# A change to a kernel

A Trainium2 kernel in raw Bass. Each change is traced through the code before it is run; then its result is given, and at the end why.

## The inputs

From the reference program:

~~~python
kernel_name = 'mk_seq_preln_d1_jaxref_r8_f2b9a6'
_drawn_inputs = setup_inputs
def setup_inputs(seed: int=0):
    np.random.seed(seed)
    _w = jnp.asarray
    def _L0_attn_setup():
        import jax, jax.numpy as jnp
        import numpy as np
        D_MODEL = 256
        N_HEADS = 16
        N_KV = 4
        GROUP = N_HEADS // N_KV
        D_K = D_MODEL // N_HEADS
        D_V = D_MODEL // N_KV
        THETA = 10000.0
        Q_DIM = N_HEADS * D_K
        K_DIM = N_KV * D_K
        V_DIM = N_KV * D_V
        def _apply_rope(t, sin, cos):
            half = t.shape[-1] // 2
            x1, x2 = (t[..., :half], t[..., half:])
            rot = jnp.concatenate([-x2, x1], axis=-1)
            return t * cos + rot * sin
        key = jax.random.key(seed)
        k1, k2, k3 = jax.random.split(key, 3)
        x = jax.random.normal(k1, (2, 256, D_MODEL), dtype=jnp.float32)
        W_attn = jax.random.normal(k2, (D_MODEL, Q_DIM + K_DIM + V_DIM), dtype=jnp.float32) * 0.02
        W_out = jax.random.normal(k3, (N_HEADS * D_V, D_MODEL), dtype=jnp.float32) * 0.02
        b_out = jnp.zeros((D_MODEL,), dtype=jnp.float32)
        return {'x': x, 'W_attn': W_attn, 'W_out': W_out, 'b_out': b_out}
    _L0_attn_in = _L0_attn_setup()
    def _L0_ffn_setup():
        import jax, jax.numpy as jnp
        import numpy as np
        EPS = 1e-08
        def _quantize(w):
            gamma = jnp.mean(jnp.abs(w))
            return jnp.clip(jnp.round(w / (gamma + EPS)), -1.0, 1.0)
        def _bitlinear(x, w):
            return jnp.matmul(x, _quantize(w).T)
        key = jax.random.key(seed)
        k1, k2, k3, k4 = jax.random.split(key, 4)
        d, h = (256, 704)
        x = jax.random.normal(k1, (4, 256, d), dtype=jnp.float32)
        w1 = jax.random.normal(k2, (h, d), dtype=jnp.float32)
        w2 = jax.random.normal(k3, (h, d), dtype=jnp.float32)
        w3 = jax.random.normal(k4, (d, h), dtype=jnp.float32)
        return {'x': x, 'w1': w1, 'w2': w2, 'w3': w3}
    _L0_ffn_in = _L0_ffn_setup()
    _d = {'L0_attn_x': _L0_attn_in['x'], 'L0_attn_W_attn': _L0_attn_in['W_attn'], 'L0_attn_W_out': _L0_attn_in['W_out'], 'L0_attn_b_out': _L0_attn_in['b_out'], 'L0_ffn_w1': _L0_ffn_in['w1'], 'L0_ffn_w2': _L0_ffn_in['w2'], 'L0_ffn_w3': _L0_ffn_in['w3']}
    _x0 = _d['L0_attn_x']
    _d['L0_attn_x'] = jax.random.normal(jax.random.fold_in(jax.random.key(seed), 1), (1, 2048, 256), dtype=_x0.dtype)
    del _x0
    return _d
def setup_inputs(seed=0):
    import zlib
    import numpy as np
    out = dict(_drawn_inputs(seed))
    spreads = {'L0_attn_b_out': (0.0, 0.304)}
    factors = {'L0_attn_W_attn': 6.77, 'L0_attn_W_out': 7.555}
    for name, (base, spread) in spreads.items():
        noise = np.random.default_rng([zlib.crc32(name.encode()), seed]).standard_normal(out[name].shape)
        drawn = base * np.exp(spread * noise) if base else spread * noise
        out[name] = jnp.asarray(drawn.astype(out[name].dtype))
    for name, factor in factors.items():
        out[name] = (out[name] * factor).astype(out[name].dtype)
    return out
~~~

## The kernel

This version passes the check below. Parts that the changes do not touch are left out, as marked.

~~~python
import concourse.bass as bass
from concourse import mybir
from contextlib import ExitStack
import numpy as np
fp32 = mybir.dt.float32
bf16 = mybir.dt.bfloat16
fp16 = mybir.dt.float16
u32 = mybir.dt.uint32
ALU = mybir.AluOpType
ACT = mybir.ActivationFunctionType
AX = mybir.AxisListType
L, D = 2048, 256
NH, NKV, DK, DV = 16, 4, 16, 64
HF = DK // 2
FF = 704
P = 128
NT = L // P
NC = L // 512
DC = D // P
NB = NH * NC
STEPS = NT // 2
KROWS = 6 * DK
MROW = KROWS
QROWS = KROWS + 4
SHIFT = 8.3125
VW = 130
POOLW = 736
FCH = [(i * P, min(P, FF - i * P)) for i in range((FF + P - 1) // P)]
OC = NH * DV // P
AHEAD = 14
LASTW = 512
ROUNDED = (3, 5)
NR = NC * 3
PSLOTS = 6
TERMS = [(0, 0), (0, 1), (1, 0), (1, 1), (0, 2), (2, 0)]
def layer(nc, x, w_qkv, w_out, b_out, w1t, w2t, w3t, cos_t, sin_t, ksin_t, ident, out):
    q_parts = nc.dram_tensor("q_parts", (3, NH, 2, HF, L), bf16, kind="Internal").ap()
    k_parts = nc.dram_tensor("k_parts", (3, NKV * DK, L), bf16, kind="Internal").ap()
    ctx = ExitStack()
    with ctx:
        def sb(name, shape, dt):
            return ctx.enter_context(nc.sbuf_tensor(name, shape, dt))
        def sem(name):
            return ctx.enter_context(nc.semaphore(name))
        QC = sb("QC", [P, NB, 512], bf16)
        KA = sb("KA", [P, NKV * L], bf16)
        VP = sb("VP", [P, NT, NKV, VW], fp16)
        PF = sb("PF", [P, 4, 1024], fp32)
        PR = sb("PR", [P, 4, 1024], fp16)
        PH = sb("PH", [P, 2, 1024], fp16)
        MX = sb("MX", [P, 4, 4], fp32)
        NM = sb("NM", [P, 4], fp32)
        R1 = sb("R1", [P, 4], fp32)
        MP = sb("MP", [P, 4, 4], bf16)
        EV = sb("EV", [P, 4, 129], fp32)
        CS = sb("CS", [P, 4, DV], fp32)
        RR = sb("RR", [P, 4], fp32)
        XS = sb("XS", [P, NT, D], fp32)
        WO = sb("WO", [P, 2, OC, D], fp16)
        WT = sb("WT", [P, 2 * DC * FF + len(FCH) * D], fp16)
        W1Q = WT[:, 0:DC * FF].rearrange("p (c n) -> p c n", c=DC)
        W2Q = WT[:, DC * FF:2 * DC * FF].rearrange("p (c n) -> p c n", c=DC)
        W3Q = WT[:, 2 * DC * FF:].rearrange("p (c n) -> p c n", c=len(FCH))
        PT = sb("PT", [P, PSLOTS, 3, 512], bf16)
        XNT = sb("XNT", [P, DC, L], fp32)
        ID = sb("ID", [P, P], fp32)
        IDB = sb("IDB", [P, P], bf16)
        IDH = sb("IDH", [P, P], fp16)
        ONES = sb("ONES", [P, P], fp32)
        BO = sb("BO", [P, D], fp32)
        ST = sb("ST", [P, NT, 6], fp32)
        MV = sb("MV", [P, NT, 2], fp32)
        RS = sb("RS", [P, 6, NT], fp32)
        WS = sb("WS", [P, 16], fp32)
        AM = sb("AM", [P, 2], fp32)
        YS = sb("YS", [P, 1], fp32)
        WC = sb("WC", [P, 8], fp32)
        SC = sb("SC", [P, 8], fp32)
        QCF = QC[:, :, :].rearrange("p b n -> p (b n)").bitcast(fp32)
        XN = PF[:, :, :].rearrange("p a b -> p (a b)").rearrange("p (t n) -> p t n", t=NT)
        VF = PF[:, :, :].rearrange("p a b -> p (a b)")
        COS = WO[:, :, :, :].rearrange("p w c n -> p (w c n)").bitcast(fp32)
        SIN = WT[:, 0:2 * L].bitcast(fp32)
        KSIN = QCF[:, 8192:10240]
        RT = QCF[:, 10240:15360].rearrange("p (s n) -> p s n", n=512)
        WQ = PR[:, :, :].rearrange("p a b -> p (a b)").bitcast(fp32)[:, 0:1280].rearrange("p (c n) -> p c n", c=DC)
        QF = QC[:, :, :].rearrange("p b n -> p (b n)").bitcast(fp16)\
            .rearrange("p (b w i e) -> p b w i e", b=NB, w=2, i=4)
        CT = KA[:, :].bitcast(fp16).rearrange("p (r i w c t) -> p r i w c t", r=2, i=2, w=2, c=OC)
        CTW = KA[:, :].bitcast(u32).rearrange("p (r i n) -> p r i n", r=2, i=2)
        WR = XNT[:, 1, :]
        X2 = PF[:, :, :].rearrange("p a b -> p (a b)").rearrange("p (t n) -> p t n", t=NT)
        T2H = PR[:, :, :].rearrange("p a b -> p (a b)").rearrange("p (c t) -> p c t", c=DC)
        T2L = XNT[:, 0, :].bitcast(fp16).rearrange("p (c t) -> p c t", c=DC)
        HP = QCF[:, 0:6144].bitcast(fp16).rearrange("p (r q f t) -> p r q f t", r=2, q=2, f=len(FCH))
        SG = QCF[:, 8192:9216].rearrange("p (r t) -> p r t", r=2)
        HD = QCF[:, 9216:11264].rearrange("p (r t) -> p r t", r=4)
        PHI = PF[:, :, :].rearrange("p a b -> p (a b)").bitcast(bf16)\
            .rearrange("p (a b two) -> p a b two", a=4, two=2)[:, :, :, 1]
        PTF = PT[:, :, :, :].rearrange("p a b c -> p (a b c)").bitcast(fp32)
        RW1, RW2, RW3 = PTF[:, 0:DC * FF], PTF[:, DC * FF:2 * DC * FF], \
            PTF[:, 2 * DC * FF:2 * DC * FF + len(FCH) * D]
        PS = ctx.enter_context(nc.psum_tensor("PS", [P, 8, 512], fp32))
        SCO = PS[:, 0:4, :]
        ACC = PS[:, 6:8, :].rearrange("p b (i n) -> p (b i) n", i=2)
        MT = PS[:, 4, :].bitcast(bf16)
        xin = [sem(f"xin{j}") for j in range(NC)]
        (wq_in, k_tab_in, q_tab_in, id_in, bo_in, wo_in) = map(sem, (
            "wq_in", "k_tab_in", "q_tab_in", "id_in", "bo_in", "wo_in"))
        rw_in = [sem(f"rw_in{i}") for i in range(3)]
        (ones_set, idb_set, cst_set) = map(sem, ("ones_set", "idb_set", "cst_set"))
        dch = sem("dch")
        (std_a, xn_ready, tr_ready, xnt_a, rw_zero) = map(sem, ("std_a", "xn_ready", "tr_ready", "xnt_a", "rw_zero"))
        (k_ready, q_ready, v_ready, v_sb, roped, hi_a, rem_p, mid_a, low_p) = map(sem, (
            "k_ready", "q_ready", "v_ready", "v_sb", "roped", "hi_a", "rem_p", "mid_a", "low_p"))
        parts_out = [sem(f"parts_out{i}") for i in range(PSLOTS)]
        q_in = [sem(f"q_in{j}") for j in range(NC + 1)]
        (k_in, k_ones, amax_d, aall_p, vscale, v_hi, vp_ready) = map(sem, (
            "k_in", "k_ones", "amax_d", "aall_p", "vscale", "v_hi", "vp_ready"))
        (wabs, wsum, wgam, w_tern) = map(sem, ("wabs", "wsum", "wgam", "w_tern"))
        s_ready = sem("s_ready")
        e_done = sem("e_done")
        x_ready = sem("x_ready")
        x_read = sem("x_read")
        nm_d = sem("nm_d")
        mt_ready = sem("mt_ready")
        m_rows = sem("m_rows")
        r_pool = sem("r_pool")
        r_dve = sem("r_dve")
        p_round = sem("p_round")
        pv_done = sem("pv_done")
        evac = sem("evac")
        rr_d = sem("rr_d")
        cs_p = sem("cs_p")
# ... lines 135 to 137 left out
        ctx_lo = sem("ctx_lo")
# ... lines 139 to 144 left out
        def kv_of(b):
            return b // (NB // NKV)
        def max_tiles(s):
            return [(1 if s < 1 else 2, (2 * s + AHEAD) % 16 + n) for n in range(2)]
        def high_part(s):
            return PH[:, ROUNDED.index(s) % 2, :] if s in ROUNDED else PHI[:, s % 4, :]
        def exponentials(eng, b, s):
            if s in ROUNDED:
                eng.wait_ge(p_round, len(ROUNDED) * b + ROUNDED.index(s) + 1)
            else:
                eng.wait_ge(e_done, 8 * b + s + 1)
        def rotated(i):
            return (None, i, 64) if i < NC else ((i - NC) % 2, (i - NC) // 2, P)
        def q_bank(j, half):
            return (6, 0, 2, 0)[j] + half
        def sent(i):
            before = [16 * (1 if n < NC else 3) for n in range(i % PSLOTS, i + 1, PSLOTS)]
            return parts_out[i % PSLOTS], sum(before)
        def v_part(h, at):
            return VP[:, h * NT // 2:(h + 1) * NT // 2, :, at:at + DV].rearrange("p t k e -> p (t k) e")
        def v_float(h):
            return VF[:, h * 2048:(h + 1) * 2048].rearrange("p (a e) -> p a e", e=DV)
        def context_half(eng, copy, done, words, m, i, hp):
            eng.wait_ge(ct_ready, m + 1)
            if m >= 2 and hp == 0:
                eng.wait_ge(y_ready, 2 * (m - 1))
            rows, banks = slice(64 * hp, 64 * hp + 64), PS[64 * i:64 * i + 64, 2 * hp:2 * hp + 2, :]
            if words:
                copy(CTW[rows, m % 2, i, :], banks.rearrange("p b n -> p (b n)").bitcast(u32)).then_inc(done, 1)
            else:
                copy(CT[rows, m % 2, i, :, :, :].rearrange("p w c t -> p (w c t)"),
                     banks.rearrange("p b n -> p (b n)").bitcast(fp16)).then_inc(done, 1)
        @block.sync
        def _(sp):
# ... lines 179 to 190 left out
            def send(i):
                half, j, _ = rotated(i)
                tok = slice(j * 512, (j + 1) * 512)
                sp.wait_ge(low_p, i + 1)
                if half is None:
                    sp.dma_start(k_parts[:, :, tok].rearrange("q r n -> r q n"), PT[0:64, i % PSLOTS, :, :]
                                 ).then_inc(parts_out[i % PSLOTS], 16)
                else:
                    for q in range(3):
                        sp.dma_start(q_parts[q, :, half, :, tok], PT[:, i % PSLOTS, q, :]
                                     ).then_inc(parts_out[i % PSLOTS], 16)
            def rows_of(g):
                return slice(DK * g, DK * (g + 1))
# ... lines 204 to 211 left out
            for j in range(NC):
                for i in range(NC + (2 * j + 1 if j else 0), min(NC + 2 * j + 3, NR)):
                    send(i)
                for i in (NC + 2 * j, NC + 2 * j + 1):
# ... lines 216 to 239 left out
        def _(pool):
# ... lines 241 to 246 left out
            def remainder(i):
                _, _, rows = rotated(i)
                pool.wait_ge(hi_a, i + 1)
                if i >= 3:
                    pool.wait_ge(low_p, i - 2)
                nc.gpsimd.tensor_tensor(RT[0:rows, 7 + i % 3, :], RT[0:rows, 4 + i % 3, :],
                                        PT[0:rows, i % PSLOTS, 0, :], ALU.subtract).then_inc(rem_p, 1)
            def low(i):
                _, _, rows = rotated(i)
                pool.wait_ge(mid_a, i + 1)
                nc.gpsimd.tensor_tensor(PT[0:rows, i % PSLOTS, 2, :], RT[0:rows, 7 + i % 3, :],
                                        PT[0:rows, i % PSLOTS, 1, :], ALU.subtract).then_inc(low_p, 1)
# ... lines 259 to 269 left out
            pool.wait_ge(rw_zero, 1)
            def pool_block(b, first=False, width=POOLW):
                for s in range(STEPS):
                    t = 8 * b + s
                    exponentials(pool, b, s)
                    if not (first and s < 4):
                        pool.wait_ge(pv_done, t - 3)
                    nc.gpsimd.tensor_tensor(PR[:, s % 4, 0:width], PF[:, s % 4, 0:width], high_part(s)[:, 0:width],
                                            ALU.subtract).then_inc(r_pool, 1)
                    if s == 3 and not first:
                        add_parts(b - 1)
            def add_parts(b):
                pool.wait_ge(evac, b + 1)
                nc.gpsimd.tensor_tensor(CS[:, :, :], EV[:, :, 0:DV], EV[:, :, DV + 1:129], ALU.add).then_inc(cs_p, 1)
            pool_block(0, first=True)
            with pool.Fori(1, NB - 2) as b:
                pool_block(b)
# ... lines 287 to 296 left out
        def _(act):
            def hi(i):
                _, _, rows = rotated(i)
                act.wait_ge(roped, i + 1)
                if i >= PSLOTS:
                    act.wait_ge(*sent(i - PSLOTS))
                nc.scalar.copy(PT[0:rows, i % PSLOTS, 0, :], RT[0:rows, 4 + i % 3, :]).then_inc(hi_a, 1)
            def mid(i):
                _, _, rows = rotated(i)
                act.wait_ge(rem_p, i + 1)
                nc.scalar.copy(PT[0:rows, i % PSLOTS, 1, :], RT[0:rows, 7 + i % 3, :]).then_inc(mid_a, 1)
            def v_out(n):
                act.wait_ge(v_ready, n + 1)
                nc.scalar.copy(VF[:, n * 512:(n + 1) * 512], PS[:, 6 + n % 2, :]).then_inc(v_sb, 1)
            def v_high(h):
                act.wait_ge(vscale, 1)
                nc.scalar.activation(v_part(h, 0), v_float(h), ACT.Copy, scale=SC[:, 5:6]).then_inc(v_hi, 1)
            def square_root(j, done):
                act.wait_ge(var_d, len(sqrts) + 1)
                nc.scalar.activation(RS[:, 1, 4 * j:4 * j + 4], RS[:, 0, 4 * j:4 * j + 4], ACT.Sqrt).then_inc(done, 1)
                sqrts.append(j)
# ... lines 318 to 334 left out
            def take_out(b):
                act.wait_ge(pv_done, 8 * b + 8)
                nc.scalar.copy(EV[:, :, :], ACC[:, :, 0:129]).then_inc(evac, 1)
            def max_rows(b):
                act.wait_ge(mt_ready, b + 1)
                nc.scalar.copy(QC[MROW:MROW + 4, bass.ds(b, 1), :].rearrange("p o n -> p (o n)"),
                               MT[MROW:MROW + 4, 0:512]).then_inc(m_rows, 1)
            def context_high(b):
                act.wait_ge(norm_d, b + 1)
                nc.scalar.copy(QF[:, bass.ds(b, 1), 0, :, :].rearrange("p o i e -> p (o i) e"),
                               CS[:, :, :]).then_inc(ctx_hi, 1)
            w_abs = (W1Q, W2Q, W3Q)
            def sum_abs(m):
                act.wait_ge(rw_in[m], 16 if m < 2 else 32)
                if m == 2:
                    act.wait_ge(rw_zero, 1)
                nc.scalar.activation(w_abs[m].rearrange("p c n -> p (c n)").bitcast(bf16), (RW1, RW2, RW3)[m],
                                     ACT.Abs, accum_out=WS[:, m:m + 1]).then_inc(wabs, 1)
            def act_block(b, first=False, ahead=2):
                for s in range(STEPS):
                    t = 8 * b + s
                    act.wait_ge(s_ready, t + 1)
                    if first and s in (0, 2):
                        act.wait_ge(vp_ready, 1 + s // 2)
                    if not (first and s < 4):
                        act.wait_ge(pv_done, t - 3)
                    nc.scalar.activation(PF[:, s % 4, :].rearrange("p (k n) -> p k n", k=2),
                                         SCO[:, 2 * (s % 2):2 * (s % 2) + 2, :], ACT.Exp).then_inc(e_done, 1)
                    if s in ROUNDED:
                        act.wait_ge(e_done, t + 1)
                        nc.scalar.copy(PH[:, ROUNDED.index(s) % 2, :], PF[:, s % 4, :]).then_inc(p_round, 1)
                    if s == 1 and not first:
                        take_out(b - 1)
                    if s == 6 and ahead >= 1:
                        max_rows(b + 1)
                    if s == 7 and not first:
                        context_high(b - 1)
                    if first and s in (3, 5, 7):
                        sum_abs((s - 3) // 2)
                    if s == 4 and ahead == 0:
                        act.wait_ge(wo_scale, 1)
                        nc.scalar.activation(WO[:, 0, :, :].rearrange("p c n -> p (c n)"), WR, ACT.Copy,
# ... lines 377 to 380 left out
            max_rows(0)
            act_block(0, first=True)
            with act.Fori(1, NB - 2) as b:
                act_block(b)
            act_block(NB - 2, ahead=1)
            act_block(NB - 1, ahead=0)
            take_out(NB - 1)
            def norm_high(j):
                for c in range(DC):
                    act.wait_ge(t2_ready, 2 * j + c + 1)
                    nc.scalar.copy(T2H[:, c, j * 512:(j + 1) * 512], PS[:, 6 + c, :]).then_inc(t2_hi, 1)
# ... lines 392 to 401 left out
            def hidden_hi(i):
                j, f = divmod(i, len(FCH))
                act.wait_ge(hid_d, i + 1)
                if j >= 2:
                    act.wait_ge(o_ready, 4 * (j - 1))
                rows = FCH[f][1]
                nc.scalar.copy(HP[0:rows, j % 2, 0, f, :], HD[0:rows, i % 4, :]).then_inc(hh_a, 1)
            NG = NC * len(FCH)
# ... lines 410 to 422 left out
        def _(dve):
            count = [0]
            def step(ins):
                ins.then_inc(dch, 1)
                count[0] += 1
                return count[0]
            def need(n):
                dve.wait_ge(dch, n)
            def rstd(j, std, n):
                r = [RS[:, k, 4 * j:4 * j + 4] for k in range(6)]
                nc.vector.tensor_scalar(r[0], MV[:, 4 * j:4 * j + 4, 1], 1e-5, None, ALU.add).then_inc(var_d, 1)
                dve.wait_ge(var_d, n)
                dve.wait_ge(std, j + 1)
                need(step(nc.vector.reciprocal(r[2], r[1])))
                need(step(nc.vector.tensor_tensor(r[3], r[2], r[2], ALU.mult)))
                need(step(nc.vector.tensor_tensor(r[4], r[3], r[0], ALU.mult)))
                need(step(nc.vector.tensor_scalar(r[3], r[4], -0.5, 1.5, ALU.mult, ALU.add)))
                need(step(nc.vector.tensor_tensor(r[5], r[2], r[3], ALU.mult)))
            def normalised(j, to, done):
                for n in range(4 * j, 4 * j + 4):
                    nc.vector.tensor_scalar(to[:, n, :], XS[:, n, :], MV[:, n, 0:1], RS[:, 5, n:n + 1],
                                            ALU.subtract, ALU.mult).then_inc(done, 1)
            def layer_norm(j):
                dve.wait_ge(xin[j], 16)
                for n in range(4 * j, 4 * j + 4):
                    at = step(nc.vector.bn_stats(ST[:, n, :], XS[:, n, :]))
                for n in range(4 * j, 4 * j + 4):
                    need(at - 3 + n - 4 * j)
                    last = step(nc.vector.bn_aggr(MV[:, n, :], ST[:, n, :]))
                need(last)
                rstd(j, std_a, j + 1)
                normalised(j, XN, xn_ready)
            def rope(i):
# ... lines 456 to 463 left out
                if half is None:
# ... lines 465 to 467 left out
                    need(step(nc.vector.tensor_tensor(RT[0:64, p2, :], kp[64:128, :], KSIN[64:128, tok], ALU.mult)))
                else:
                    dve.wait_ge(q_ready, j + 1)
                    qa, qb = PS[:, q_bank(j, half), :], PS[:, q_bank(j, 1 - half), :]
                    step(nc.vector.tensor_tensor(RT[:, p1, :], qa, COS[:, tok], ALU.mult))
                    need(step(nc.vector.tensor_tensor(RT[:, p2, :], qb, SIN[:, tok], ALU.mult)))
                nc.vector.tensor_tensor(RT[0:rows, 4 + i % 3, :], RT[0:rows, p1, :], RT[0:rows, p2, :],
                                        ALU.subtract if half == 0 else ALU.add).then_inc(roped, 1)
            layer_norm(0)
            dve.wait_ge(id_in, 16)
# ... lines 478 to 487 left out
            def largest_v(h):
                dve.wait_ge(v_sb, NC * (h + 1))
                return nc.vector.tensor_reduce(AM[:, h:h + 1], VF[:, h * 2048:(h + 1) * 2048], AX.X, ALU.max,
                                               apply_absolute_value=True)
# ... lines 492 to 494 left out
            def maximum(b, u):
                dve.wait_ge(x_ready, 16 * b + u + 1)
                if u == 0 and not (isinstance(b, int) and b == 0):
                    dve.wait_ge(nm_d, 5 * b - 4)
                nc.vector.tensor_reduce(MX[:, u // 4, u % 4:u % 4 + 1], PS[:, 4 + u % 2, :], AX.X,
                                        ALU.max).then_inc(x_read, 1)
            def split_max(b, k):
                if k == 0:
                    dve.wait_ge(x_read, 16 * b + 16)
                    ins = nc.vector.tensor_reduce(NM[:, :], MX[:, :, :], AX.X, ALU.max, negate=True)
                else:
                    dve.wait_ge(nm_d, 5 * b + k)
                    ins = (None,
                           lambda: nc.vector.tensor_copy(MP[:, :, 0], NM[:, :]),
                           lambda: nc.vector.tensor_tensor(R1[:, :], NM[:, :], MP[:, :, 0], ALU.subtract),
                           lambda: nc.vector.tensor_copy(MP[:, :, 1], R1[:, :]),
                           lambda: nc.vector.tensor_tensor(MP[:, :, 2], R1[:, :], MP[:, :, 1], ALU.subtract))[k]()
                ins.then_inc(nm_d, 1)
            def normalise(b, k):
                if k == 0:
                    dve.wait_ge(evac, b + 1)
                    nc.vector.reciprocal(RR[:, :], EV[:, :, DV]).then_inc(rr_d, 1)
                else:
                    dve.wait_ge(rr_d, b + 1)
                    dve.wait_ge(cs_p, b + 1)
                    rr = RR[:, :].rearrange("p (i o) -> p i o", o=1).to_broadcast([P, 4, DV])
                    nc.vector.tensor_tensor(CS[:, :, :], CS[:, :, :], rr, ALU.mult).then_inc(norm_d, 1)
            def context_low(b):
                dve.wait_ge(ctx_hi, b + 1)
                at = QF[:, bass.ds(b, 1), :, :, :]
                nc.vector.tensor_tensor(at[:, :, 1, :, :].rearrange("p o i e -> p (o i) e"), CS[:, :, :],
                                        at[:, :, 0, :, :].rearrange("p o i e -> p (o i) e"),
                                        ALU.subtract).then_inc(ctx_lo, 1)
            def ternary(i, k):
                raw, q = ((RW1, W1Q), (RW2, W2Q), (RW3, W3Q))[i]
                if k == 0:
                    need(step(nc.vector.tensor_scalar(raw, raw, WS[:, 12 + i:13 + i], -1.0, ALU.mult, ALU.max)))
                elif k == 1:
                    need(step(nc.vector.tensor_scalar(raw, raw, 1.0, 12582912.0, ALU.min, ALU.add)))
                else:
                    nc.vector.tensor_scalar(q.rearrange("p c n -> p (c n)"), raw, -12582912.0, None,
                                            ALU.add).then_inc(w_tern, 1)
            def weights(at):
                if at == 2:
                    dve.wait_ge(wsum, 1)
                    need(step(nc.vector.tensor_scalar(WS[:, 8:11], PS[:, 4, 256:259], 1.0 / (D * FF), 1e-8,
                                                      ALU.mult, ALU.add)))
                    nc.vector.reciprocal(WS[:, 12:15], WS[:, 8:11]).then_inc(wgam, 1)
                    dve.wait_ge(wgam, 1)
                if at in (4, 5):
                    dve.wait_ge(wo_in, 16)
                    need(step(nc.vector.tensor_reduce(AM[:, at - 4:at - 3], WR[:, (at - 4) * 1024:(at - 3) * 1024], AX.X,
                                                      ALU.max, apply_absolute_value=True)))
                if at == 5:
                    nc.vector.tensor_reduce(WC[:, 0:1], AM[:, :], AX.X, ALU.max).then_inc(wo_amax, 1)
                if at in (6, 7, 8):
                    ternary(0, at - 6)
                if at == 9:
                    dve.wait_ge(wo_all, 1)
                    power_of_two(WC, wo_scale)
                    dve.wait_ge(dch, count[0])
                    nc.vector.tensor_tensor(YS[:, :], WC[:, 6:7], SC[:, 6:7], ALU.mult).then_inc(wo_scale, 1)
                if at in (10, 11, 12):
                    ternary(1, at - 10)
                if at in (13, 14):
                    h = slice((at - 13) * OC // 2, (at - 12) * OC // 2)
                    dve.wait_ge(wo_hi, 1)
                    nc.vector.scalar_tensor_tensor(
                        out=WO[:, 1, h, :], in0=WR.rearrange("p (c n) -> p c n", c=OC)[:, h, :], scalar=WC[:, 5:6],
                        in1=WO[:, 0, h, :], op0=ALU.mult, op1=ALU.subtract).then_inc(wo_lo, 1)
            def dve_block(b, first=False, ahead=2):
                width = POOLW if ahead >= 2 else LASTW
                for s in range(STEPS):
                    t = 8 * b + s
                    exponentials(dve, b, s)
                    if not (first and s < 4):
                        dve.wait_ge(pv_done, t - 3)
                    nc.vector.tensor_tensor(PR[:, s % 4, width:], PF[:, s % 4, width:], high_part(s)[:, width:],
                                            ALU.subtract).then_inc(r_dve, 1)
                    if not first and s in (4, 5):
                        normalise(b - 1, s - 4)
                    for n, (d, u) in enumerate(max_tiles(s)):
                        if d <= ahead:
                            maximum(b + d, u)
                        if ahead >= 1 and 1 <= 2 * s + n <= 5:
                            split_max(b + 1, 2 * s + n - 1)
                    if s == STEPS - 1 and not first:
                        context_low(b - 1)
                    if ahead < 2:
                        weights(8 * (1 - ahead) + s)
            def power_of_two(c, done):
                need(step(nc.vector.tensor_scalar(c[:, 2:3].bitcast(u32), c[:, 1:2].bitcast(u32), 0x7f800000, None,
                                                  ALU.bitwise_and)))
                need(step(nc.vector.tensor_scalar(c[:, 3:4], c[:, 2:3], 2.0 ** -100, 2.0 ** 126, ALU.max, ALU.min)))
                need(step(nc.vector.reciprocal(c[:, 4:5], c[:, 3:4])))
                step(nc.vector.tensor_scalar(c[:, 6:7], c[:, 3:4], 2.0 ** -13, None, ALU.mult))
                nc.vector.tensor_scalar(c[:, 5:6], c[:, 4:5], 2.0 ** 13, None, ALU.mult).then_inc(done, 1)
            def v_low(h):
                dve.wait_ge(vscale, 1)
                dve.wait_ge(v_hi, h + 1)
                nc.vector.scalar_tensor_tensor(
                    out=v_part(h, DV + 1), in0=v_float(h), scalar=SC[:, 5:6], in1=v_part(h, 0),
                    op0=ALU.mult, op1=ALU.subtract).then_inc(vp_ready, 1)
            for u in range(16):
                maximum(0, u)
                if u == 0:
                    need(step(largest_v(1)))
                    nc.vector.tensor_reduce(SC[:, 0:1], AM[:, :], AX.X, ALU.max).then_inc(amax_d, 1)
                if u == 3:
                    dve.wait_ge(aall_p, 1)
                    power_of_two(SC, vscale)
            for k in range(5):
                split_max(0, k)
            for h in range(2):
                v_low(h)
            for u in range(AHEAD):
                maximum(1, u)
            dve_block(0, first=True)
            with dve.Fori(1, NB - 2) as b:
                dve_block(b)
            dve_block(NB - 2, ahead=1)
            dve_block(NB - 1, ahead=0)
            dve.wait_ge(wo_scale, 2)
            def norm_low(j):
                for c in range(DC):
                    dve.wait_ge(t2_hi, 2 * j + c + 1)
                    tok = slice(j * 512, (j + 1) * 512)
                    nc.vector.tensor_tensor(T2L[:, c, tok], PS[:, 6 + c, :], T2H[:, c, tok],
                                            ALU.subtract).then_inc(t2_lo, 1)
            for hp in range(2):
                context_half(dve, nc.vector.tensor_copy, ct_d, True, 0, 0, hp)
            for k in range(2):
                normalise(NB - 1, k)
            context_low(NB - 1)
            for n in range(NT):
                if n % 2 == 0 and n < NT - 2:
                    for hp in range(2):
                        context_half(dve, nc.vector.tensor_copy, ct_d, True, n // 2 + 1, 0, hp)
                dve.wait_ge(y_ready, n + 1)
                dve.wait_ge(bo_p, n + 1)
                need(step(nc.vector.scalar_tensor_tensor(
                    out=XS[:, n, :], in0=PS[:, 4 + n % 2, 0:D], scalar=YS[:, 0:1], in1=XS[:, n, :],
                    op0=ALU.mult, op1=ALU.add)))
                need(step(nc.vector.bn_stats(ST[:, n, :], XS[:, n, :])))
                nc.vector.bn_aggr(MV[:, n, :], ST[:, n, :]).then_inc(y_read, 1)
                if n % 4 == 3:
                    dve.wait_ge(y_read, n + 1)
                    rstd(n // 4, std2_a, NC + n // 4 + 1)
                    normalised(n // 4, X2, x2_ready)
                if n % 4 == 1 and n >= 5:
                    norm_low(n // 4 - 1)
                if n == 10:
                    for k in range(3):
                        ternary(2, k)
            NG = NC * len(FCH)
            def hidden_lo(i):
                j, f = divmod(i, len(FCH))
                rows = FCH[f][1]
                dve.wait_ge(hh_a, i + 1)
                nc.vector.tensor_tensor(HP[0:rows, j % 2, 1, f, :], HD[0:rows, i % 4, :], HP[0:rows, j % 2, 0, f, :],
                                        ALU.subtract).then_inc(hl_d, 1)
            def results(j):
                for i in range(4):
                    n = 4 * j + i
                    dve.wait_ge(o_ready, n + 1)
                    nc.vector.tensor_tensor(XS[:, n, :], XS[:, n, :], PS[:, 6 + n % 2, 0:D], ALU.add).then_inc(o_sb, 1)
            for i in range(NG):
                if i == 2:
                    norm_low(NC - 1)
                rows = FCH[i % len(FCH)][1]
                dve.wait_ge(sig_a, i + 1)
                if i >= 4:
# ... lines 667 to 674 left out
            results(NC - 1)
        @block.tensor
        def _(pe):
            def q_tile(j):
                if j == 3:
                    pe.wait_ge(roped, NC + 4)
                for half in range(2):
                    for c in range(DC):
                        last = nc.tensor.matmul(PS[:, q_bank(j, half), :], WQ[:, c, P * (1 + half):P * (2 + half)],
                                                XNT[:, c, j * 512:(j + 1) * 512], start=c == 0, stop=c == DC - 1)
                last.then_inc(q_ready, 1)
            def v_tile(n):
                if n == 0:
                    pe.wait_ge(roped, NC + 2)
                if n >= 2:
                    pe.wait_ge(v_sb, n - 1)
                for i in range(2):
                    tt = 2 * n + i
                    for c in range(DC):
                        last = nc.tensor.matmul(PS[:, 6 + n % 2, i * D:(i + 1) * D], XNT[:, c, tt * P:(tt + 1) * P],
                                                WQ[:, c, 3 * P:3 * P + NKV * DV], start=c == 0, stop=c == DC - 1)
                last.then_inc(v_ready, 1)
            pe.wait_ge(id_in, 16)
            for j in range(NC):
                tok = slice(j * 512, (j + 1) * 512)
                if j >= 2:
                    pe.wait_ge(xnt_a, 2 * (j - 1))
                for i in range(4):
                    n = 4 * j + i
                    pe.wait_ge(xn_ready, n + 1)
                    for c in range(DC):
                        last = nc.tensor.transpose(PS[:, 2 * (j % 2) + c, i * P:(i + 1) * P],
                                                   XN[:, n, c * P:(c + 1) * P], ID[:])
                last.then_inc(tr_ready, 1)
                if j == 0:
                    pe.wait_ge(wq_in, 16)
                pe.wait_ge(xnt_a, 2 * (j + 1))
                if j >= 2:
                    pe.wait_ge(roped, j - 1)
                for c in range(DC):
                    last = nc.tensor.matmul(PS[:, 4 + j % 2, :], WQ[:, c, 0:P], XNT[:, c, tok],
                                            start=c == 0, stop=c == DC - 1)
                last.then_inc(k_ready, 1)
                if j == 1:
                    q_tile(0)
            for j in (1, 2):
                q_tile(j)
            for n in range(2 * NC):
                v_tile(n)
                if n == 4:
                    q_tile(3)
            def max_tile(b, u):
                i, c = divmod(u, 4)
                if not (isinstance(b, int) and b == 0 and u < 2):
                    pe.wait_ge(x_read, 16 * b + u - 1)
                nc.tensor.matmul(PS[:, 4 + u % 2, :],
                                 QC[0:KROWS, bass.ds(b, 1), i * P:(i + 1) * P].rearrange("p o n -> p (o n)"),
                                 KA[0:KROWS, bass.ds(kv_of(b) * L + c * 512, 512)],
                                 start=True, stop=True).then_inc(x_ready, 1)
            def max_transposes(b):
                pe.wait_ge(nm_d, 5 * b + 5)
                for i in range(4):
                    last = nc.tensor.transpose(MT[MROW:MROW + 4, i * P:(i + 1) * P], MP[:, i, :], IDB[:])
                last.then_inc(mt_ready, 1)
            def scores(b, s):
                for k in range(2):
                    last = nc.tensor.matmul(SCO[:, 2 * (s % 2) + k, :],
                                            KA[0:QROWS, bass.ds(kv_of(b) * L + (2 * s + k) * P, P)],
                                            QC[0:QROWS, bass.ds(b, 1), :].rearrange("p o n -> p (o n)"),
                                            start=True, stop=True)
                last.then_inc(s_ready, 1)
            def product(b, s, k):
                for i in range(4):
                    col = k * 512 + i * P
                    for w, (p, cols) in enumerate(((high_part(s), 129), (PR[:, s % 4, :], 65 if s in ROUNDED else 129))):
                        last = nc.tensor.matmul(
                            ACC[:, i, 0:cols], p[:, col:col + P],
                            VP[:, 2 * s + k, bass.ds(kv_of(b), 1), 0:cols].rearrange("p o e -> p (o e)"),
                            start=(s == 0 and k == 0 and i % 2 == 0 and w == 0),
                            stop=(s == STEPS - 1 and k == 1 and w == 1), skip_group_check=True)
                return last
            def tile(b, s, n, ahead):
                d, u = max_tiles(s)[n]
                if d <= ahead:
                    max_tile(b + d, u)
            def pe_block(b, first=False, ahead=2):
                for s in range(STEPS):
                    t = 8 * b + s
                    if s < STEPS - 2 or ahead >= 1:
                        pe.wait_ge(e_done, t + 1)
                        if s < STEPS - 2:
                            scores(b, s + 2)
                        else:
                            if s == STEPS - 2:
                                pe.wait_ge(m_rows, b + 2)
                            scores(b + 1, s - (STEPS - 2))
                    if s != 5:
                        tile(b, s, 0, ahead)
                    if s == 1 and ahead == 1:
                        pe.wait_ge(ones_set, 1)
                        pe.wait_ge(wabs, 3)
                        pe.wait_ge(x_read, 16 * NB)
                        nc.tensor.matmul(PS[:, 4, 256:259], ONES[:], WS[:, 0:3], start=True, stop=True).then_inc(wsum, 1)
                    if s == 4 and ahead == 1:
                        pe.wait_ge(wgam, 1)
                    if s == 0 and not first:
                        pe.wait_ge(evac, b)
                    pe.wait_ge(r_pool, t + 1)
                    product(b, s, 0)
                    if s == 5:
                        if ahead >= 2:
                            pe.wait_ge(m_rows, b + 2)
                        tile(b, s, 0, ahead)
                    tile(b, s, 1, ahead)
                    pe.wait_ge(r_dve, t + 1)
                    product(b, s, 1).then_inc(pv_done, 1)
                    if s == 4 and ahead >= 1:
                        if ahead >= 2:
                            pe.wait_ge(x_read, 16 * (b + 2) + max_tiles(4)[0][1] + 1)
                        max_transposes(b + 1)
            pe.wait_ge(k_in, 16 * len(TERMS))
            pe.wait_ge(roped, NC)
            pe.wait_ge(q_in[0], 16 * len(TERMS))
            pe.wait_ge(k_ones, 1)
            pe.wait_ge(idb_set, 2)
            pe.wait_ge(cst_set, 2)
            for u in range(16):
                max_tile(0, u)
            pe.wait_ge(x_read, 16)
            max_transposes(0)
            pe.wait_ge(m_rows, 1)
            pe.wait_ge(roped, NR)
            pe.wait_ge(q_in[1], 16 * len(TERMS))
            for u in range(AHEAD):
                max_tile(1, u)
                if u in (0, 6):
                    scores(0, u // 6)
            pe.wait_ge(vp_ready, 2)
            pe.wait_ge(v_sb, 2 * NC)
            pe.wait_ge(q_in[2], 16 * len(TERMS))
            pe_block(0, first=True)
            pe.wait_ge(q_in[3], 16 * len(TERMS))
            pe.wait_ge(q_in[4], 16 * len(TERMS))
            with pe.Fori(1, NB - 3, 2) as b:
                pe_block(b)
                pe_block(b + 1)
            pe_block(NB - 3)
            pe_block(NB - 2, ahead=1)
            pe_block(NB - 1, ahead=0)
            def turn(m):
                if m >= 1:
                    pe.wait_ge(ct_a, 2 * m)
                    pe.wait_ge(ct_d, 2 * m)
                pe.wait_ge(ctx_lo, (NH - 1) * NC + m // 2 + 1)
                for h in range(NH):
                    hp, c = h % 2, h // 2
                    for w in range(2):
                        last = nc.tensor.transpose(
                            PS[:, 2 * hp + w, c * P // 2:(c + 1) * P // 2].bitcast(fp16),
                            QF[:, h * NC + m // 2, w, 2 * (m % 2):2 * (m % 2) + 2, :].rearrange("p i e -> p (i e)"),
                            IDH[:])
                last.then_inc(ct_ready, 1)
            def project(n):
                pe.wait_ge((ct_d, ct_a)[n % 2], 2 * (n // 2 + 1))
                if n >= 2:
                    pe.wait_ge(y_read, n - 1)
                for c in range(OC):
                    for k, (w, v) in enumerate(((0, 0), (0, 1), (1, 0))):
                        last = nc.tensor.matmul(PS[:, 4 + n % 2, 0:D], CT[:, n // 2 % 2, n % 2, w, c, :],
                                                WO[:, v, c, :], start=(c == 0 and k == 0),
                                                stop=(c == OC - 1 and k == 2))
                last.then_inc(y_ready, 1)
            def second_turn(j):
                if j >= 1:
                    pe.wait_ge(t2_lo, 2 * j)
                for c in range(DC):
                    for i in range(4):
                        pe.wait_ge(x2_ready, 4 * j + i + 1)
                        last = nc.tensor.transpose(PS[:, 6 + c, i * P:(i + 1) * P],
                                                   X2[:, 4 * j + i, c * P:(c + 1) * P], ID[:])
                    last.then_inc(t2_ready, 1)
            pe.wait_ge(e_done, 8 * NB)
            turn(0)
            pe.wait_ge(wo_lo, 2)
            for m in range(NT // 2):
                if 0 < m < NT // 2 - 1:
                    turn(m + 1)
                project(2 * m)
                if m == 0:
                    turn(1)
                if m % 2 == 0 and m >= 2:
                    second_turn(m // 2 - 1)
                project(2 * m + 1)
            def up(i):
                j, f = divmod(i, len(FCH))
                h0, rows = FCH[f]
                tok = slice(j * 512, (j + 1) * 512)
                if i >= 3:
                    pe.wait_ge(hid_d, i - 2)
                for w, wq in enumerate((W1Q, W2Q)):
                    for c in range(DC):
                        for k, part in enumerate((T2H, T2L)):
                            last = nc.tensor.matmul(PS[0:rows, 2 * (i % 3) + w, :], wq[:, c, h0:h0 + rows],
                                                    part[:, c, tok], start=(c == 0 and k == 0),
                                                    stop=(c == DC - 1 and k == 1))
                last.then_inc(g_ready, 1)
            def down(j):
                pe.wait_ge(hl_d, (j + 1) * len(FCH))
                for i in range(4):
                    n = 4 * j + i
                    if n >= 2:
                        pe.wait_ge(o_sb, n - 1)
                    for f, (_, rows) in enumerate(FCH):
                        for k in range(2):
                            last = nc.tensor.matmul(PS[:, 6 + n % 2, 0:D], HP[0:rows, j % 2, k, f, i * P:(i + 1) * P],
                                                    W3Q[0:rows, f, :], start=(f == 0 and k == 0),
                                                    stop=(f == len(FCH) - 1 and k == 1))
                    last.then_inc(o_ready, 1)
            pe.wait_ge(w_tern, 3)
            for j in range(NC):
                if j == 0:
                    pe.wait_ge(y_read, NT)
                pe.wait_ge(t2_lo, 2 * (j + 1))
                for f in range(len(FCH)):
                    up(j * len(FCH) + f)
                    if j == 0 and f == 2:
# ... lines 901 to 906 left out
def kernel(**inputs):
    import concourse.bacc as bacc
    from concourse.bass_utils import run_bass_kernel_spmd
    def arr(name):
        return np.ascontiguousarray(inputs["L0_" + name])
# ... lines 912 to 920 left out
    arrays = {
# ... lines 922 to 928 left out
        "cos_t": np.tile(np.cos(ang) * half, (P // HF, 1)),
        "sin_t": np.tile(np.sin(ang) * half, (P // HF, 1)),
        "ksin_t": np.tile(np.concatenate([np.sin(ang) * -half, np.sin(ang) * half]), (NKV, 1)),
# ... lines 932 to 934 left out
    args = [nc.dram_tensor(n + "_dram", a.shape, fp32, kind="ExternalInput").ap() for n, a in arrays.items()]
    out = nc.dram_tensor("out_dram", (L, D), fp32, kind="ExternalOutput").ap()
# ... lines 937 to 940 left out
~~~

## The check

Each version is built for the chip and then run in the instruction-level simulator with its race detector on. The run must end, and the outputs must be finite and agree with the reference within bounds. A version can fail by a data race, a semaphore race, a deadlock, NaN or inf, wrong values, a read of memory that it has not written, or a refusal by the build. The simulator fills memory that was never written with NaN and refuses most reads of bytes that still belong to an earlier tile.

## Change 1, to the kernel above

~~~diff
--- before.py
+++ after.py
@@ -29,7 +29,7 @@
 OC = NH * DV // P
 AHEAD = 14
 LASTW = 512
-ROUNDED = (3, 5)
+ROUNDED = ()
 NR = NC * 3
 PSLOTS = 6
 TERMS = [(0, 0), (0, 1), (1, 0), (1, 1), (0, 2), (2, 0)]
@@ -578,7 +578,7 @@
                             maximum(b + d, u)
                         if ahead >= 1 and 1 <= 2 * s + n <= 5:
                             split_max(b + 1, 2 * s + n - 1)
-                    if s == STEPS - 1 and not first:
+                    if s == STEPS - 2 and not first:
                         context_low(b - 1)
                     if ahead < 2:
                         weights(8 * (1 - ahead) + s)
@@ -757,40 +757,47 @@
                 d, u = max_tiles(s)[n]
                 if d <= ahead:
                     max_tile(b + d, u)
+            def later_scores(b, s, ahead):
+                if s < STEPS - 3 or ahead >= 1:
+                    pe.wait_ge(e_done, 8 * b + s + 2)
+                    if s < STEPS - 3:
+                        scores(b, s + 3)
+                    else:
+                        if s == STEPS - 3:
+                            pe.wait_ge(m_rows, b + 2)
+                        scores(b + 1, s - (STEPS - 3))
             def pe_block(b, first=False, ahead=2):
                 for s in range(STEPS):
                     t = 8 * b + s
-                    if s < STEPS - 2 or ahead >= 1:
-                        pe.wait_ge(e_done, t + 1)
-                        if s < STEPS - 2:
-                            scores(b, s + 2)
-                        else:
-                            if s == STEPS - 2:
-                                pe.wait_ge(m_rows, b + 2)
-                            scores(b + 1, s - (STEPS - 2))
-                    if s != 5:
+                    if s != 4:
                         tile(b, s, 0, ahead)
+                    if s == 0:
+                        later_scores(b, s, ahead)
+                        tile(b, s, 1, ahead)
+                        if not first:
+                            pe.wait_ge(evac, b)
                     if s == 1 and ahead == 1:
                         pe.wait_ge(ones_set, 1)
                         pe.wait_ge(wabs, 3)
                         pe.wait_ge(x_read, 16 * NB)
                         nc.tensor.matmul(PS[:, 4, 256:259], ONES[:], WS[:, 0:3], start=True, stop=True).then_inc(wsum, 1)
-                    if s == 4 and ahead == 1:
-                        pe.wait_ge(wgam, 1)
-                    if s == 0 and not first:
-                        pe.wait_ge(evac, b)
                     pe.wait_ge(r_pool, t + 1)
                     product(b, s, 0)
-                    if s == 5:
+                    if s > 0:
+                        later_scores(b, s, ahead)
+                    if s == 4:
                         if ahead >= 2:
                             pe.wait_ge(m_rows, b + 2)
                         tile(b, s, 0, ahead)
-                    tile(b, s, 1, ahead)
+                    if s > 0:
+                        tile(b, s, 1, ahead)
                     pe.wait_ge(r_dve, t + 1)
                     product(b, s, 1).then_inc(pv_done, 1)
-                    if s == 4 and ahead >= 1:
+                    if s == 3 and ahead >= 1:
                         if ahead >= 2:
-                            pe.wait_ge(x_read, 16 * (b + 2) + max_tiles(4)[0][1] + 1)
+                            pe.wait_ge(x_read, 16 * (b + 2) + max_tiles(3)[0][1] + 1)
+                        else:
+                            pe.wait_ge(wgam, 1)
                         max_transposes(b + 1)
             pe.wait_ge(k_in, 16 * len(TERMS))
             pe.wait_ge(roped, NC)
@@ -812,6 +819,8 @@
             pe.wait_ge(vp_ready, 2)
             pe.wait_ge(v_sb, 2 * NC)
             pe.wait_ge(q_in[2], 16 * len(TERMS))
+            pe.wait_ge(e_done, 1)
+            scores(0, 2)
             pe_block(0, first=True)
             pe.wait_ge(q_in[3], 16 * len(TERMS))
             pe.wait_ge(q_in[4], 16 * len(TERMS))
~~~

### Trace

1. The hunks in order.
- `ROUNDED = ()`: alters `exponentials`, `high_part`, the column count in `product`, and the ACT copy into `PH` with `p_round`.
- DVE: `context_low(b - 1)` moves from s=7 to s=6. It touches `ctx_hi`, `CS`, `QF` and `ctx_lo`.
- PE: `later_scores` issues scores three steps ahead. It touches `e_done`, `m_rows` and banks 0-3.
- PE block: tile 1 of s=0 moves before the `evac` wait. The `m_rows` wait for bank 4 moves to s=4, and the transposes and `wgam` wait move to s=3.
- Startup: a wait for `e_done` 1, then `scores(0, 2)`.

2. Does an empty `ROUNDED` leave a bad index or modulus? `high_part` evaluates `.index` only under `if s in ROUNDED`, and `exponentials` does the same. Neither fires, so every step waits on `e_done` 8b+s+1 and uses `PHI[:, s % 4, :]`. The `p_round` waits and its only printed increment vanish together. Steps 3 and 5 now use the form the other six steps had.

3. Are the values still right at s=3 and 5? `PHI` is the upper half of the fp32 word. Its residual is below about 2^-7 of the value and is stored in fp16 in `PR`. With exponentials of order e^8.3 the residual is in the tens, well inside fp16. The residual product now takes 129 columns, so it also multiplies the low V part: 64 high, one column of ones, 64 low. This larger residual has its low-V product included. Numerics hold.

4. PF reuse: exp(t) waits `pv_done` t-3, which is the product of step t-4, the last user of slot s%4. With PHI at s=3 and 5, PE reads PF directly, and `pv_done` covers that. Pool and DVE reads of PF come before `r_pool` and `r_dve`, which PE awaits before the products.

5. Score banks. At step s, `later_scores` waits `e_done` 8b+s+2, so exp(s+1) has finished, then writes scores s+3 in pair (s+3)%2 = (s+1)%2.
- s=0: `e_done` 8b+2, scores(b,3) in banks 2,3, last read by exp(b,1).
- s=4: `e_done` 8b+6, scores(b,7), same pair as exp(b,5).
- s=5,6,7: scores(b+1,0), (b+1,1), (b+1,2) after `e_done` 8b+7, 8b+8, 8b+9. Pairs 0,1,0 were last read by exp(b,6), exp(b,7), exp(b+1,0).

ACT reads only the other pair meanwhile.
At startup scores(0,0) and (0,1) are issued in the u loop and (0,2) after `e_done` 1. Block 0 then begins with (0,3). No step is missing or doubled. In the last block s=0..4 issue scores 3..7 and nothing after.

6. Can the extra lead deadlock ACT and PE? exp(b,s+1) needs `pv_done` 8b+s-2, the product of s-3, already issued, and `s_ready` for scores s+1, issued two steps earlier.
At s=0, `evac` b comes from `take_out(b-1)` after exp(b,1). That needs scores(b,1), issued at s=6 of the previous block, and `pv_done` 8b, whose increment is already queued.
At s=1 PE needs exp(b,2); its scores came at the previous s=7. At startup exp(0,0) needs `vp_ready` 1, from `v_low(0)`, which stands before DVE's `maximum(1, u)` loop. Later in block 0, `sum_abs(0)` sits before exp(0,4), which PE needs at s=3. It waits on `rw_in[0]`; the issuing sync lines are left out.

7. Max tiles: u is 14,15 (d=1) at s=0, then 0,1 / 2,3 / 4,5 / 6,7 / ... / 12,13 (d=2). DVE takes both at its step s. Tile 1 of s=3 (u=5) is issued after `e_done` 8b+5. exp(b,4) depends on `pv_done` 8b+1 and on `s_ready` for scores(b,4), issued at PE s=1, so it does not need DVE to pass s=3. At s=0, tile 15 is now ahead of `evac`, in the same order in `x_ready`. At s=7, tile 13 follows `e_done` 8b+9. exp(b+1,0) sits on ACT after `context_high(b-1)`, whose `norm_d` b comes from DVE s=5. No cycle.

8. Are the transposes at s=3 too early? `split_max(b+1, k)` runs for 2s+n = 1..5: k=0 at s=0, k=1,2 at s=1, k=3,4 at s=2. So `nm_d` 5(b+1)+5 is reached at DVE s=2. Bank 4 was last written by u=4 at s=3, and PE waits `x_read` 16(b+2)+5, since `max_tiles(3)[0][1]` is (6+14)%16 = 4. That value means `maximum(b+2,4)` is done, and DVE reaches it at its s=3. Meanwhile u=5 is in bank 5, a different bank.

9. Next use of bank 4 is u=6 at s=4. PE waits `m_rows` b+2 first. The count is 1 after `max_rows(0)`, then b+2 after ACT s=6 of block b. Could that wait hang? ACT must run exp(b,6), with scores(b,6) issued at s=3 and `pv_done` 8b+3 from step 2. Then `max_rows(b+1)` waits `mt_ready` b+2, issued at the end of s=3. All precede. `max_tile` itself also waits `x_read` 16(b+2)+5. Tile 7 in bank 5 waits for u=5 read.
Is `m_rows` b+2 ahead of scores(b+1,0)? Yes, by the wait at s=5, in the ahead=1 case too.
MP is rewritten at DVE s=1 of the next block after exp(b+1,1), whose scores were issued after these transposes on PE, where matmuls finish in program order.

10. Block NB-2, ahead=1: only tiles 14,15 are issued, at s=0. The sum matmul at s=1 waits `x_read` 1024, reached at DVE s=0. DVE s=2 waits `wsum`, reads bank 4 and increments `wgam` on the following reciprocal. PE waits `wgam` before the transposes at s=3, so the bank is read by then; k=4 is before `weights(2)` at s=2. PE waits `wgam` only after issuing product 3, so nothing DVE needs for s=2 stands behind it.

11. `context_low(b-1)` at DVE s=6 waits `ctx_hi` b, which ACT gives after exp(b,7). That exp needs scores(b,7), issued at PE s=4, and `pv_done` 8b+4, which needs `r_dve` 8b+4. `context_high` needs `norm_d` b from DVE s=5, and `max_rows` precedes through step 9. None depends on DVE finishing s=6. PE's `r_dve` 8b+7 was incremented earlier in s=6. In the last block ACT s=4 waits `wo_scale` 1, given at DVE s=1. `weights(13)` waits `wo_hi`; its increment line is left out near ACT s=4.
The CS read is now safer: `add_parts(b)` waits `evac` b+1, which needs `pv_done` 8b+8, hence `r_dve` 8b+8, issued on the strict-FIFO VectorE queue after this read. Writing QF block b-1 is safe too, since its scores are long consumed.

12. ACC: the first product of block b follows `evac` b as before, and start still clears each bank once, on i even. Loading is also unchanged in reach: block 0 reads QC 0,1,2, with `q_in[2]` awaited before it.

13. Weighing: no fault was found. The riskiest new access is the s=3 transpose into bank 4 followed by u=6. It is closed by `x_read` 16(b+2)+5, `wgam`, and `pe.wait_ge(m_rows, b + 2)` at s=4. Residual doubt lies in left-out sync, pool and ACT lines. The forecast is a pass.

Verdict before the run: it passes the check (chance of passing: 90 in 100).

### Result

The version passed the check.

## Why change 1 passed

A near version failed with a data race:

~~~text
RaceCondition: Single-core race (core 0)
WRITE(CS) without proper synchronization with prior op READ(CS) which is DVE instruction #216, but this WRITE is only synchronized with DVE instructions through #214.
Prior Instruction I-1419 : DVE TensorTensor out=[dt.float16@QC_set:R[DVE_tmp_1432][[32768, 128], [1, 256]]] in=[dt.float32@CS_set:[[256, 128], [1, 256]], dt.float16@QC_set:R[DVE_tmp_1426][[32768, 128], [1, 256]]] op=AluOpType.subtract  update:S[ctx_lo]++1
[cut]
~~~

From that version to this one:

~~~diff
--- before.py
+++ after.py
@@ -579,5 +579,5 @@
                         if ahead >= 1 and 1 <= 2 * s + n <= 5:
                             split_max(b + 1, 2 * s + n - 1)
-                    if s == STEPS - 1 and not first:
+                    if s == STEPS - 2 and not first:
                         context_low(b - 1)
                     if ahead < 2:
~~~

The weakest place is `CS`. In block b the DVE's `context_low(b - 1)` reads it, and in block b+1 Pool's `add_parts(b)` overwrites it after `pool.wait_ge(evac, b + 1)`. That wait reaches back through `pv_done` 8b+8 to `r_dve` 8b+8, the DVE subtraction of s=7.

With `if s == STEPS - 2 and not first:`, the read stands before that subtraction on the in-order VectorE queue, so the chain covers it.

In the near version the read stands at `STEPS - 1`, behind the subtraction and both `maximum` calls (u=12, 13). The message has the read as #216 and the write ordered only through #214, likely the u=12 maximum. Pool's s=3 needs exp(b+1,3). Its scores are now issued at PE s=0, after tile 14, which waited for u=12 to be read. The message does not name the writer; Pool's `add_parts` is the likely one.

Before the change, scores(b+1,3) were issued at PE s=1, behind product(b+1,0,1) and its `r_dve` 8b+9. That subtraction follows the late read, so it was protected. Issuing scores three ahead removed this cover. The deciding rule, that every read needs an ordered path to the next write, comes from the message; strict FIFO on VectorE comes from the Trainium skill's PSUM page.

The trace in hindsight. The forecast was right. Step 11 decided it: it follows `evac` b+1 to `pv_done` 8b+8 and `r_dve` 8b+8, "issued on the strict-FIFO VectorE queue after this read". That is the path the near version lacks. The step did not trace that the earlier three-ahead scores had removed the old cover. Step 6 (`rw_in[0]`, with the sync lines unseen) and step 11 (`wo_hi`, increment unseen) rested on left-out lines. The simulator pass settles both doubts there, as well as the values judged in step 3; it settles nothing about the chip.

To carry over. When PE issues scores further ahead, check each buffer reused across blocks: the last read must stand before the increment that the next writer's wait reaches, because a later product's wait may have been its only cover.
